# A change to a kernel

A Trainium2 kernel in raw Bass. Each change is traced through the code before it is run; then its result is given, and at the end why.

## The inputs

From the reference program:

~~~python
kernel_name = 'mk_decoder_preln_d1_seqx_r8_f31f26'
~~~

The reference program's inputs, by name, type and shape:

~~~text
x: float32 [16, 128, 128]
ctx_512: float32 [16, 128, 64]
L0_attn_A_log: float32 [128, 16]
L0_attn_D_param: float32 [128]
L0_attn_Wd: float32 [128, 128]
L0_attn_bd: float32 [128]
L0_attn_WB: float32 [128, 16]
L0_attn_bB: float32 [16]
L0_attn_WC: float32 [128, 16]
L0_attn_bC: float32 [16]
L0_attn_Wr: float32 [128, 4]
L0_attn_br: float32 [4]
L0_attn_up_w: float32 [4, 128, 512]
L0_attn_up_b: float32 [4, 512]
L0_attn_down_w: float32 [4, 512, 128]
L0_attn_down_b: float32 [4, 128]
L0_attn_ln_w: float32 [128]
L0_attn_ln_b: float32 [128]
L0_xattn_Wq: float32 [128, 128]
L0_xattn_bq: float32 [128]
L0_xattn_Wk: float32 [64, 128]
L0_xattn_bk: float32 [128]
L0_xattn_Wv: float32 [64, 128]
L0_xattn_bv: float32 [128]
L0_ffn_wg: float32 [128, 8]
L0_ffn_fc1_w: float32 [8, 512, 128]
L0_ffn_fc1_b: float32 [8, 512]
L0_ffn_fc2_w: float32 [8, 512, 128]
L0_ffn_fc2_b: float32 [8, 128]
L0_ffn_ln_gamma: float32 [128]
L0_ffn_ln_beta: float32 [128]
~~~

## The kernel

This version passes the check below. Parts that the changes do not touch are left out, as marked.

~~~python
from contextlib import ExitStack
import concourse.bass as bass
from concourse import mybir
ALU = mybir.AluOpType
ACT = mybir.ActivationFunctionType
AX = mybir.AxisListType
F32 = mybir.dt.float32
BF16 = mybir.dt.bfloat16
U32 = mybir.dt.uint32
I32 = mybir.dt.int32
P = 128
TILES = 16
GT = 4
PG = TILES // GT
GW = GT * P
SIZES = (4, 4, 4, 4)
G = len(SIZES)
START = [sum(SIZES[:g]) for g in range(G)]
TOKENS = TILES * P
NS = 16
UNITS = G * NS
CTXD = 64
E1 = 4
E2 = 8
FT = 4
HID = FT * P
NROW = 2 * NS + 1
CAP = 2 * int(1.25 * ((TOKENS + E2 - 1) // E2))
CT = CAP // P
SLOTS = E2 * CAP
LATE = SIZES[-1] * P
EARLY = CAP - LATE
EARLY_TOKENS = TOKENS - LATE
LT = LATE // P
LATE0 = E2 * EARLY
EQ = LATE0 // GW
QN = SLOTS // GW
ROW = P + 1
NOWHERE = 0x7F000000
EPS = 1e-5
GATE_EPS = 1.1920929e-07
CLIP_DB = 2.0
CLIP_H = 100.0
LOW = -3.0e38
C_UPB, C_FCB, C_BD, C_D, C_BQ, C_BK = 0, 16, 48, 49, 50, 51
NVEC = 52
A_RING, A_BATCH, HC_RING, H_RING = 8, 4, 3, 3
def tiles_of(g):
    return range(START[g], START[g] + SIZES[g])
def downs(g, e):
    return 4 * START[g] + e * SIZES[g]
PRE = [[NS * (p - 1) + step for step in (*range(15), 17)] for p in range(PG)]
KV = [[27, 28, 30], [43, 44, 46], [51, 53, 54], [58, 62, 63]]
ATT = [
    {"DVE": {0: 38, 2: 40, 3: 41, 4: 42, 9: 47, 13: 51, 14: 52, 17: 55, 19: 57, 22: 60},
# ... lines 56 to 71 left out
PLACES = {1: 75, 2: 86, 3: 102}
FIRSTS = [75, 75, 76, 76, 77, 77, 78, 78, 86, 86, 87, 87, 102, 102, 102, 102]
SECONDS_SLOT = 87
SECONDS = [88] * 2 + [90] * 8 + [95] * 2
EARLY_SLOT = 101
HERE = (2, 3)
LAST_SLOT = 103
FC = [7 + e for e in range(E2)]
def pre_at(k, step):
    return next((p for p in range(PG) if PRE[p][step] == k), None)
def mix_at(k, step):
    g, r = divmod(k - NS - 1 - step, NS)
    return g if r == 0 and 0 <= g < G else None
def kv_at(k, step):
    return next((g for g in range(G) if KV[g][step] == k), None)
def att_at(k, step, engine):
    return next((g for g in range(G) if ATT[g][engine][step] == k), None)
def counted(g):
    return range(0, START[2]) if g == 1 else tiles_of(g)
def count_at(k, step, engine):
    g = att_at(k, step, engine)
    return None if g == 0 else g
def places_at(k):
    return next((g for g in PLACES if PLACES[g] == k), None)
FIRST_SLOT = PRE[0][0]
def decoder_layer(nc, x, ctx, A_log, D_param, Wd, bd, WB, bB, WC, bC, Wr, br, up_w, up_b, down_w,
                  down_b, ln_w, ln_b, Wq, bq, Wk, bk, Wv, bv, wg, fc1_w, fc1_b, fc2_w, fc2_b,
                  ln_gamma, ln_beta, out):
    with ExitStack() as st:
        def sb(name, shape, dt=F32):
            return st.enter_context(nc.sbuf_tensor(name, shape, dt))
        def sem(name):
            return st.enter_context(nc.semaphore(name))
        x_tok = sb("x_tok", [P, TILES, P])
        xrow = sb("xrow", [P, TILES, ROW])
        xn = xrow[:, :, 0:P]
# ... lines 108 to 114 left out
        bcm = sb("bcm", [P, GT, NROW])
# ... lines 116 to 137 left out
        xe_early = sb("xe_early", [P, E2, ROW])
        xe_tok = sb("xe_tok", [P, 2, LT, ROW])
        xe_flat = w2[:].rearrange("p e t d -> p (e t d)")
        xeT = xe_flat[:, 0:2 * LATE].rearrange("p (b n) -> p b n", b=2)
        xeT_early = xe_flat[:, 2 * LATE:2 * LATE + LATE0]
        yslot = sb("yslot", [P, 2, GW])
        first_y = yD[:, :].rearrange("p (i d) -> p i d", d=P)
        second_y = xT[:, :].rearrange("p (i d) -> p i d", d=P)
        blank = yslot[:].rearrange("p b n -> p (b n)")[:, 0:GT * ROW].rearrange("p (j n) -> p j n", n=ROW)
# ... lines 147 to 161 left out
        slots_in = nc.dram_tensor("slots_in", [SLOTS, ROW], F32)
        y_rows = nc.dram_tensor("y_rows", [2 * TOKENS, P], F32)
# ... lines 164 to 169 left out
        ident = sb("ident", [P, P])
# ... lines 171 to 223 left out
        bank = [st.enter_context(nc.psum_tensor(f"bank{i}", [P, GW], F32)) for i in range(8)]
        C_BANK, MIX_BANK, DOWN_BANK, ATT_BANK = 1, 2, 5, 7
        PRE_BANK = MIX_BANK
        B_BANKS = (0, 3)
        UP_BANKS = (4, 6)
        EARLY_BANKS = (DOWN_BANK, MIX_BANK)
        def row_bank(p):
            return PRE_BANK if p else DOWN_BANK
# ... lines 232 to 234 left out
        dve_done = sem("dve_done")
# ... lines 236 to 241 left out
        u_done, w_done = sem("u_done"), sem("w_done")
        relu_done, delta_done = sem("relu_done"), sem("delta_done")
        acc_done = sem("acc_done")
        biased = {w: sem(f"biased{w}") for w in (1, 3, 4)}
        cols_ps, cols_done, A_exp = sem("cols_ps"), sem("cols_done"), sem("A_exp")
        xT_ps = [sem(f"xT_ps{k}") for k in range(3)]
        xT_done = [sem(f"xT_done{k}") for k in range(3)]
        z_ps, bc_ps, sp_exp, sp_ln = sem("z_ps"), sem("bc_ps"), sem("sp_exp"), sem("sp_ln")
# ... lines 250 to 252 left out
        a_done, B_ps, C_ps, y_started, summed = sem("a_done"), sem("B_ps"), sem("C_ps"), sem("y_started"), sem("summed")
# ... lines 254 to 273 left out
        N_CONST = 13
        at = {}
        def quad(t, p):
            return t[:, p * GW:(p + 1) * GW]
        def quads(p):
            return slice(p * GT, (p + 1) * GT)
        def width(g):
            return SIZES[g] * P
        def grp(t, g):
            return t[:, START[g] * P:START[g] * P + width(g)]
        def gsl(g):
            return slice(START[g], START[g] + SIZES[g])
        def csl(g):
            return slice(counted(g).start, counted(g).stop)
        def pre_of(g):
            return START[g] // GT
        def count_bank(g):
            return ATT_BANK if g < G - 2 else C_BANK
        def drive_of(k):
            return bank[B_BANKS[k % 2]][:, 0:width(k // NS)]
        def state_of(k):
            return h[:, k % H_RING, 0:width(k // NS)]
        def decay_of(k):
            return a[:, k % A_RING, 0:SIZES[k // NS], :]
        def read_of(k):
            return hc[:, k % HC_RING, 0:width(k // NS)]
        def tiles3(t):
            return t.rearrange("p (j n) -> p j n", n=P)
        def wait_normed(engine, k, g):
            if ("normed", k, g) in at:
                engine.wait_ge(dve_done, at["normed", k, g])
            else:
                engine.wait_ge(normed[k], g + 1 if k else g)
        @block.vector
        def _(v):
            n = [0]
            def do(ins):
                ins.then_inc(dve_done, 1)
                n[0] += 1
                return n[0]
            def link(ins):
                v.wait_ge(dve_done, do(ins))
            def ln_stats(src, sl, g, k):
                for i in range(sl.start, sl.stop):
                    do(v.bn_stats(stats[:, i, :], src[:, i, :]))
                v.wait_ge(dve_done, n[0])
                for i in range(sl.start, sl.stop):
                    do(v.bn_aggr(mv[:, i, :], stats[:, i, :]))
                v.wait_ge(dve_done, n[0])
                root_input(sl, k, g)
# ... lines 324 to 372 left out
            def split_rows(g):
                v.wait_ge(bc_ps, g + 1)
                v.wait_ge(ld_w, 16 * N_W)
                if g:
                    v.wait_ge(rows_ps, g)
                link(v.tensor_tensor(bcm[:, :, 0:2 * NS],
                                     bank[row_bank(g)][:, 0:GT * 2 * NS].rearrange("p (j s) -> p j s", j=GT),
                                     bbc_b[:].unsqueeze(1).to_broadcast([P, GT, 2 * NS]), ALU.add))
                at["bc", g] = n[0]
                link(v.tensor_reduce(bcm[:, :, 2 * NS], bcm[:, :, 0:NS], AX.X, ALU.max,
                                     apply_absolute_value=True))
                at["bcmax", g] = n[0]
            def first_rows():
                v.wait_ge(rows_ps, 1)
                do(v.tensor_copy(rows[:, 0, :], bank[row_bank(0)][0:3 * NROW, 0:GW // 2].bitcast(BF16)))
                at["rows", 0] = n[0]
# ... lines 389 to 419 left out
            def decide(g):
                v.wait_ge(worst_ps, g + 1)
                link(v.tensor_reduce(worst[:, g:g + 1], bank[PRE_BANK][0:1, 0:P], AX.X, ALU.max))
                at["worst", g] = n[0]
                link(v.tensor_scalar(flags[:, g:g + 1], worst[:, g:g + 1], CLIP_H * 0.999, None, ALU.is_gt))
            def drive(k):
                g = k // NS
                v.wait_ge(B_ps, k + 1)
                v.wait_ge(u_done, pre_of(g) + 1)
                do(v.tensor_tensor(drive_of(k), drive_of(k), grp(u, g), ALU.mult))
                at["b", k] = n[0]
            def scan(k, clipped):
                v.wait_ge(dve_done, at["b", k])
                v.wait_ge(a_done, k + 1)
                if k >= H_RING:
                    v.wait_ge(dve_done, at["hc", k - H_RING])
# ... lines 436 to 636 left out
                v.wait_ge(dve_done, n[0])
            def around(k):
                for e in range(E1):
                    if (g := mix_at(k, 4 * e + 9)) is not None:
                        add_expert(g, e)
                if k == PRE[0][0]:
                    v.wait_ge(ld_x[0], 16)
                    ln_stats(x_tok, quads(0), 0, 0)
                    center_here(0, 0, quads(0), xn, x_tok)
                if k == PRE[0][1]:
                    decays()
                    v.wait_ge(ld_x[1], 16)
                    ln_stats(x_tok, quads(1), 1, 0)
                if (g := pre_at(k, 5)) is not None:
                    split_rows(g)
                    if g == 0:
                        for p in range(2, PG):
                            v.wait_ge(ld_x[p], 16)
                        ln_stats(x_tok, slice(2 * GT, TILES), 2, 0)
                        first_rows()
                if (g := pre_at(k, 11)) is not None:
                    bound_drive(g)
                if (g := pre_at(k, 12)) is not None:
                    bound_state(g)
                if (g := pre_at(k, 14)) is not None:
                    decide(g)
                if (g := mix_at(k, 1)) is not None:
                    route_first(g)
                if (g := mix_at(k, 4)) is not None:
                    gate_first(g)
                if (g := att_at(k, 0, "DVE")) is not None:
                    v.wait_ge(dve_done, at["acc", g, E1 - 1])
# ... lines 669 to 709 left out
            link(v.tensor_scalar(home[:], iota8[:], float(LATE), float(LATE0), ALU.mult, ALU.add))
            for k in range(FIRST_SLOT, 0):
                slot(k)
            drive(0)
            def units_of(p):
                return range(NS * p, NS * (p + 1) if p < PG - 1 else UNITS)
            def scan_groups(p):
# ... lines 717 to 862 left out
        def _(pool):
# ... lines 864 to 899 left out
            def add_bias(sl, w):
                pool.tensor_tensor(x_tok[:, sl, :], x_tok[:, sl, :],
                                   affine[:, w, :].unsqueeze(1).to_broadcast([P, sl.stop - sl.start, P]), ALU.add
                                   ).then_inc(biased[w], 1)
            roots = [0]
            def inverse_root(sl, g, k):
                pool.wait_ge(dve_done, at["stats", k, g])
                root = pool.tensor_tensor(rstd[:, sl], vpe[:, sl], nhalf[:, 0:sl.stop - sl.start], ALU.pow)
                if (k, g) == (0, 0) or k in (1, 2, 3) and g in HERE:
                    root.then_inc(rstd_done[k], 1)
                    return
                root.then_inc(root_done, 1)
                roots[0] += 1
                pool.wait_ge(root_done, roots[0])
                pool.tensor_tensor(nmr[:, sl], nmr[:, sl], rstd[:, sl], ALU.mult).then_inc(rstd_done[k], 1)
            def split_rows(g):
                def part(r, src):
                    return pool.tensor_copy(parts[:, :, r * NROW:(r + 1) * NROW], src[:])
                def rest(dst, src, r):
                    return pool.tensor_tensor(dst[:], src[:], parts[:, :, r * NROW:(r + 1) * NROW], ALU.subtract)
                pool.wait_ge(dve_done, at["bcmax", g])
                part(0, bcm).then_inc(split_step, 1)
                pool.wait_ge(split_step, 4 * g + 1)
                rest(rem, bcm, 0).then_inc(split_step, 1)
                pool.wait_ge(split_step, 4 * g + 2)
                part(1, rem).then_inc(split_step, 1)
                pool.wait_ge(split_step, 4 * g + 3)
                rest(bcm, rem, 1).then_inc(split_step, 1)
                pool.wait_ge(split_step, 4 * g + 4)
                part(2, bcm).then_inc(parts_done, 1)
# ... lines 930 to 938 left out
                    pool.wait_ge(summed, k)
                pool.wait_ge(dve_done, at["hc", k])
                pool.tensor_tensor(grp(yD, g), grp(yD, g), read_of(k), ALU.add).then_inc(summed, 1)
            for k in range(FIRST_SLOT, LAST_SLOT + 1):
                if 0 <= k - 1 < UNITS:
                    add_state(k - 1)
                if k == PRE[0][0]:
                    inverse_root(quads(0), 0, 0)
                if k == PRE[0][1]:
                    inverse_root(quads(1), 1, 0)
                if (g := pre_at(k, 5)) is not None:
                    split_rows(g)
                    if g == 0:
                        inverse_root(slice(2 * GT, TILES), 2, 0)
                if (g := pre_at(k, 15)) is not None:
                    wait_normed(pool, 0, g)
                    pool.wait_ge(ld_affine, 16 * N_AFFINE)
                    add_bias(quads(g), 1)
                if (g := pre_at(k, 7)) is not None and g:
                    pool.wait_ge(sp_ln, g + 1)
                    pool.wait_ge(relu_done, g + 1)
                    pool.tensor_tensor(quad(delta, g), quad(delta, g), z1[:], ALU.add).then_inc(delta_done, 1)
                if (g := pre_at(k, 8)) is not None:
                    pool.wait_ge(delta_done, g + 1)
                    pool.wait_ge(xT_done[0], g + 1)
                    pool.tensor_tensor(quad(u, g), quad(delta, g), quad(xT, g), ALU.mult).then_inc(u_done, 1)
                if (g := pre_at(k, 11)) is not None and g:
                    pool.wait_ge(dve_done, at["boundmax", g])
                    pool.wait_ge(absx_done, g + 1)
                    pool.tensor_tensor(z2[:], z2[:], absx[:], ALU.mult).then_inc(w_done, 1)
# ... lines 969 to 1017 left out
        def _(act):
# ... lines 1019 to 1030 left out
            def turn(k, g, dst, b):
                act.wait_ge(xT_ps[k], g + 1)
                act.activation(dst, bank[b][:, 0:dst.shape[-1]], ACT.Copy).then_inc(xT_done[k], 1)
            def decay(k):
                g, s = k // NS, k % NS
                if s == 0:
                    act.wait_ge(delta_done, pre_of(g) + 1)
                if k >= A_RING:
                    act.wait_ge(dve_done, at["h", k - A_RING])
                act.activation(decay_of(k)[:, :, 1:P], tiles3(grp(delta, g))[:, :, 1:P], ACT.Exp,
                               scale=A_sb[:, s:s + 1]).then_inc(a_done, 1)
            def normalize(k, g, sl, dst, src):
                act.wait_ge(rstd_done[k], min(g, 2) + 1 if k == 0 else g + 1)
                for i in range(sl.start, sl.stop):
                    ins = act.activation(dst[:, i, :], src[:, i, :], ACT.Identity, bias=nmr[:, i:i + 1],
                                         scale=rstd[:, i:i + 1])
                ins.then_inc(normed[k], 1)
            def exp_scores(g, k):
                sl = csl(g) if k else gsl(g)
                act.wait_ge(dve_done, at["dif", k, g])
                act.activation(ex[:, k, sl, :], dif[:, k, sl, :], ACT.Exp).then_inc(ex_done[k], 1)
# ... lines 1052 to 1056 left out
                    act.wait_ge(dn_ps, downs((m - 2) // E1, (m - 2) % E1 + 1))
                act.activation(hid[:, m % 2, f, 0:width(g)], bank[UP_BANKS[f % 2]][:, 0:width(g)], ACT.Silu,
                               bias=cols[:, C_UPB + i:C_UPB + i + 1]).then_inc(hid_done, 1)
            for k in range(FIRST_SLOT, LAST_SLOT + 1):
                if (g := pre_at(k, 1)) is not None and g:
                    normalize(0, g, quads(g), xn, x_tok)
                if (g := att_at(k, 1, "ACT")) is not None and g not in HERE:
                    normalize(1, g, gsl(g), acc, acc)
                if (g := att_at(k, 4, "ACT")) is not None and g not in HERE:
                    normalize(2, g, gsl(g), xn, x_tok)
                if (g := att_at(k, 14, "ACT")) is not None and g not in HERE:
                    normalize(3, g, gsl(g), xn, x_tok)
                if (g := pre_at(k, 4)) is not None:
                    act.wait_ge(sp_exp, 2 * g + 1)
                    act.activation(z0[:], z0[:], ACT.Exp, scale=-1.0).then_inc(sp_exp, 1)
                if (g := mix_at(k, 3)) is not None:
                    exp_scores(g, 0)
                if (g := pre_at(k, 11)) is not None:
                    if g:
                        act.wait_ge(dve_done, at["hbound", g - 1])
                    act.wait_ge(delta_done, g + 1)
# ... lines 1078 to 1084 left out
                                       ).then_inc(p_done if j == SIZES[g] - 1 else p_step, 1)
                if (g := count_at(k, 18, "ACT")) is not None:
                    exp_scores(g, 1)
                if k % A_BATCH == 0:
                    for i in range(k + A_BATCH, k + 2 * A_BATCH):
                        if 0 <= i < UNITS:
                            decay(i)
                if (g := pre_at(k, 4)) is not None:
                    act.wait_ge(sp_exp, 2 * g + 2)
                    if g:
                        act.wait_ge(dve_done, at["bound", g - 1])
                    act.activation(z1[:], z0[:], ACT.Ln, bias=1.0).then_inc(sp_ln, 1)
                if (g := pre_at(k, 7)) is not None:
                    act.wait_ge(xT_done[0], g + 1)
                    act.activation(quad(yD, g), quad(xT, g), ACT.Copy, scale=cols[:, C_D:C_D + 1]
                                   ).then_inc(y_started, 1)
                if (g := pre_at(k, 2)) is not None:
                    turn(0, g, quad(xT, g), PRE_BANK)
                if (g := pre_at(k, 3)) is not None:
                    act.wait_ge(z_ps, g + 1)
                    if g:
                        if g > 1:
# ... lines 1107 to 1110 left out
                                   bias=cols[:, C_BD:C_BD + 1]).then_inc(sp_exp, 1)
                    act.activation(quad(delta, g), bank[MIX_BANK][:], ACT.Relu,
                                   bias=cols[:, C_BD:C_BD + 1]).then_inc(relu_done, 1)
                if (g := pre_at(k, 7)) is not None and g:
                    act.wait_ge(rows_ps, g + 1)
                    if g >= 2:
                        act.wait_ge(summed, NS * (g - 1))
                    act.activation(rows[:, g % 2, :], bank[PRE_BANK][0:3 * NROW, 0:GW // 2].bitcast(BF16),
                                   ACT.Copy).then_inc(rows_done, 1)
                if (g := pre_at(k, 6)) is not None:
                    act.wait_ge(sp_ln, g + 1)
                    act.activation(absx[:], quad(xT, g), ACT.Abs).then_inc(absx_done, 1)
                if (e := next((e for e in range(E2) if FC[e] == k), None)) is not None:
                    act.wait_ge(fcT_ps, e + 1)
                    act.activation(fc1T[:, e, :], bank[ATT_BANK][:], ACT.Copy).then_inc(fcT_done, 1)
                if (g := mix_at(k, 6)) is not None:
                    act.wait_ge(gT_ps, g + 1)
                    act.activation(gT[:, 0:width(g)], bank[MIX_BANK][0:8, 0:width(g)], ACT.Copy).then_inc(gT_done, 1)
                if (g := mix_at(k, 8)) is not None:
                    act.wait_ge(init_ps, g + 1)
                    act.activation(acc[:, gsl(g), :], tiles3(bank[MIX_BANK][:, 0:width(g)]), ACT.Copy).then_inc(init_done, 1)
                if (g := kv_at(k, 0)) is not None:
# ... lines 1133 to 1152 left out
                if (g := att_at(k, 15, "ACT")) is not None:
                    turn(2, g, grp(xT, g), ATT_BANK)
                for i in range(E1 * FT):
                    if (g := mix_at(k, i)) is not None:
                        silu(g, i)
            for h2 in range(EQ):
                act.wait_ge(early_ps, h2 + 1)
# ... lines 1160 to 1199 left out
        def _(pe):
# ... lines 1201 to 1204 left out
            def claim(b, reader):
                if read[b]:
                    pe.wait_ge(*read[b])
                read[b] = reader
                return bank[b]
# ... lines 1210 to 1220 left out
            def send_B(k):
                if k >= 2:
                    pe.wait_ge(dve_done, at["h", k - 2])
                broadcast_row(B_BANKS[k % 2], k % NS, k // NS, B_ps)
            def send_C(k):
                if k:
                    pe.wait_ge(dve_done, at["hc", k - 1])
                broadcast_row(C_BANK, NS + k % NS, k // NS, C_ps)
            def broadcast_row(b, row, g, done):
                p = pre_of(g)
                at_col = START[g] * P - p * GW
                wait_rows(p)
                pe.matmul(bank[b][:, 0:width(g)], selid[:, row:row + 1].to_broadcast([3 * NROW, P]),
                          rows[:, p % 2, at_col:at_col + width(g)],
                          start=True, stop=True).then_inc(done, 1)
# ... lines 1236 to 1249 left out
                                    w2[:, e, f, :], start=(f == 0), stop=(f == FT - 1))
                ins.then_inc(dn_ps, 1)
            def around(k):
                if (g := pre_at(k, 2)) is not None:
                    turn_xn(0, g, quads(g), PRE_BANK)
                if (g := pre_at(k, 3)) is not None:
                    o = claim(MIX_BANK, (relu_done, g + 1))
                    pe.wait_ge(ld_w, 16 * N_W)
                    pe.wait_ge(xT_done[0], g + 1)
                    pe.matmul(o[:], wd_sb[:], quad(xT, g), start=True, stop=True).then_inc(z_ps, 1)
                if (g := pre_at(k, 4)) is not None:
                    o = claim(row_bank(g), (dve_done, at["bc", g]))
                    for j in range(GT):
                        i = g * GT + j
                        ins = pe.matmul(o[:, j * 2 * NS:(j + 1) * 2 * NS], xT[:, i * P:(i + 1) * P], wbc_sb[:],
                                        start=True, stop=True)
                    ins.then_inc(bc_ps, 1)
                if (g := pre_at(k, 7)) is not None:
                    o = claim(row_bank(g), (rows_done, g) if g else (dve_done, at["rows", 0]))
                    pe.wait_ge(parts_done, g + 1)
                    for j in range(GT):
                        ins = pe.transpose(o[0:3 * NROW, j * P // 2:(j + 1) * P // 2].bitcast(BF16),
                                           parts[:, j, :], ident_bf[:])
                    ins.then_inc(rows_ps, 1)
                if (g := pre_at(k, 10)) is not None:
                    o = claim(PRE_BANK, (dve_done, at["bmax", g]))
                    wait_rows(g)
                    pe.matmul(o[:], selid[:, NROW - 1:NROW].to_broadcast([3 * NROW, P]), rows[:, g % 2, :],
                              start=True, stop=True).then_inc(bmax_ps, 1)
                if (g := pre_at(k, 13)) is not None:
                    o = claim(PRE_BANK, (dve_done, at["worst", g]))
                    pe.wait_ge(dve_done, at["bound", g])
                    pe.transpose(o[0:1, 0:P], bound[:, g:g + 1], ident[:]).then_inc(worst_ps, 1)
                if (e := next((e for e in range(E2) if FC[e] == k), None)) is not None:
                    o = claim(ATT_BANK, (fcT_done, e + 1))
                    pe.wait_ge(ld_fc, 16 * N_FC)
                    for f in range(FT):
                        ins = pe.transpose(o[:, f * P:(f + 1) * P], fc1raw[:, e, f, :], ident[:])
                    ins.then_inc(fcT_ps, 1)
                if k >= 0:
                    around_attention(k)
                    around_mixture(k)
            def next_up(k):
                for i in range(E1 * FT):
                    if (g := mix_at(k, i)) is not None:
                        if i == 0:
                            pe.wait_ge(ld_moe1, 16 * N_MOE1)
                            pe.wait_ge(summed, NS * (g + 1))
                        up(g, i)
            def around_mixture(k):
                if (g := mix_at(k, 0)) is not None:
                    o = claim(MIX_BANK, (dve_done, at["lg", 0, g]))
                    pe.wait_ge(ld_w2, 16 * N_W2)
                    for j in range(SIZES[g]):
                        i = START[g] + j
                        if j == 0:
                            pe.wait_ge(summed, NS * (g + 1))
                        ins = pe.matmul(o[:, j * E1:(j + 1) * E1], yD[:, i * P:(i + 1) * P], wr_sb[:],
                                        start=True, stop=True)
                    ins.then_inc(lg_ps[0], 1)
                if (g := mix_at(k, 6)) is not None:
                    o = claim(MIX_BANK, (gT_done, g + 1))
                    pe.wait_ge(dve_done, at["gate", g])
                    for j in range(SIZES[g]):
                        ins = pe.transpose(o[0:8, j * P:(j + 1) * P], gate[:, START[g] + j, :], ident[:])
                    ins.then_inc(gT_ps, 1)
                for half in range(2):
                    if (g := mix_at(k, 7 + half)) is None:
                        continue
                    o = bank[MIX_BANK] if half else claim(MIX_BANK, (init_done, g + 1))
                    if half == 0:
                        pe.wait_ge(gT_done, g + 1)
                    for j in range(half * SIZES[g] // 2, (half + 1) * SIZES[g] // 2):
                        i = START[g] + j
                        pe.matmul(o[:, j * P:(j + 1) * P], yD[:, i * P:(i + 1) * P], ident[:],
                                  start=True, stop=False)
                        ins = pe.matmul(o[:, j * P:(j + 1) * P], gT[:, j * P:(j + 1) * P], bias1[:],
                                        start=False, stop=True)
                    if half:
                        ins.then_inc(init_ps, 1)
                for e in range(E1):
                    for j in range(GT):
                        if (g := mix_at(k, 4 * e + 5 + j)) is not None and j < SIZES[g]:
                            down(g, e, j)
            def turn_early():
                pe.wait_ge(ld_early, 16)
# ... lines 1336 to 1400 left out
                    pe.matmul(o[:, nc_:2 * nc_], ones_bf[:], oh_bf[:, :, csl(g), :], start=True,
                              stop=True).then_inc(cum_ps, 1)
            for k in range(FIRST_SLOT, LAST_SLOT + 1):
                if k == 0:
                    send_B(0)
                    send_B(1)
                    send_C(0)
                if 0 <= k and k + 2 < UNITS:
                    send_B(k + 2)
                around(k)
                if k >= 0:
                    next_up(k + 1)
                if 0 <= k and k + 1 < UNITS:
                    send_C(k + 1)
            def early_down(e):
                pe.wait_ge(hid1_done, FT * (e + 1))
                if e == GT:
# ... lines 1418 to 1496 left out
_INS = ['x', 'ctx_512', 'L0_attn_A_log', 'L0_attn_D_param', 'L0_attn_Wd', 'L0_attn_bd', 'L0_attn_WB',
# ... lines 1498 to 1502 left out
def kernel(**inputs):
# ... lines 1504 to 1509 left out
    for name in _INS:
        arr = _np.ascontiguousarray(inputs[name])
        arrays[f"in_{name}_dram"] = arr
        args.append(nc.dram_tensor(f"in_{name}_dram", arr.shape, _mybir.dt.from_np(arr.dtype),
                                   kind="ExternalInput").ap())
    args.append(nc.dram_tensor("out_0_dram", (TILES, P, P), F32, kind="ExternalOutput").ap())
# ... lines 1516 to 1519 left out
~~~

## The check

Each version is built for the chip and then run in the instruction-level simulator with its race detector on. The run must end, and the outputs must be finite and agree with the reference within bounds. A version can fail by a data race, a semaphore race, a deadlock, NaN or inf, wrong values, a read of memory that it has not written, or a refusal by the build. The simulator fills memory that was never written with NaN and refuses most reads of bytes that still belong to an earlier tile. The race detector takes semaphore waits and drains, with what follows from them, as order. Queue order serves between TensorE's matmuls and transposes, except in the row-tile case below; on another engine it does not order a compute instruction's write after an earlier compute instruction's read, whatever the distance. It also counts as data races, when nothing orders them, two engines on one PSUM bank and 32-partition quadrant, reads included; two matmuls from different row tiles of one tiling mode into one bank and quadrant; and two Pool instructions in which different Q7 cores both read or both write the same 16 partitions, the cores being counted from each operand's start partition. A wait on an engine's compute instruction covers its earlier compute instructions. Most reads of SBUF or PSUM bytes last written under another tensor's name are refused, padding included.

## Change 1, to the kernel above

~~~diff
--- before.py
+++ after.py
@@ -49,7 +49,38 @@
     return range(START[g], START[g] + SIZES[g])
 def downs(g, e):
     return 4 * START[g] + e * SIZES[g]
-PRE = [[NS * (p - 1) + step for step in (*range(15), 17)] for p in range(PG)]
+PRE = [
+    {"DVE": {5: -11, 11: -5, 12: -4, 14: -2, 0: -16},
+     "POOL": {5: -11, 7: -9, 8: -8, 11: -5, 15: 1},
+     "ACT": {1: -15, 2: -14, 3: -13, 4: -12, 6: -10, 7: -9, 9: -7, 11: -5},
+     "PE": {2: -14, 3: -13, 4: -12, 7: -9, 9: -7, 10: -6, 12: -4, 13: -3}},
+    {"DVE": {5: 5, 11: 11, 12: 12, 14: 14, 0: 0},
+     "POOL": {5: 5, 7: 7, 8: 8, 11: 11, 15: 17},
+     "ACT": {1: 1, 2: 2, 3: 3, 4: 4, 6: 6, 7: 7, 9: 9, 11: 11},
+     "PE": {2: 2, 3: 3, 4: 4, 7: 7, 9: 9, 10: 10, 12: 12, 13: 13}},
+    {"DVE": {5: 21, 11: 27, 12: 28, 14: 30, 0: 16},
+     "POOL": {5: 21, 7: 23, 8: 24, 11: 27, 15: 33},
+     "ACT": {1: 17, 2: 18, 3: 19, 4: 20, 6: 22, 7: 23, 9: 25, 11: 27},
+     "PE": {2: 18, 3: 19, 4: 20, 7: 23, 9: 25, 10: 26, 12: 28, 13: 29}},
+    {"DVE": {5: 37, 11: 43, 12: 44, 14: 46, 0: 32},
+     "POOL": {5: 37, 7: 39, 8: 40, 11: 43, 15: 49},
+     "ACT": {1: 33, 2: 34, 3: 35, 4: 36, 6: 38, 7: 39, 9: 41, 11: 43},
+     "PE": {2: 34, 3: 35, 4: 36, 7: 39, 9: 41, 10: 42, 12: 44, 13: 45}},
+]
+MIX = [
+    {"DVE": {1: 18, 4: 21},
+     "ACT": {3: 20, 6: 23, 8: 25},
+     "PE": {0: 17, 6: 23, 7: 24, 8: 25}},
+    {"DVE": {1: 34, 4: 37},
+     "ACT": {3: 36, 6: 39, 8: 41},
+     "PE": {0: 33, 6: 39, 7: 40, 8: 41}},
+    {"DVE": {1: 50, 4: 53},
+     "ACT": {3: 52, 6: 55, 8: 57},
+     "PE": {0: 49, 6: 55, 7: 56, 8: 57}},
+    {"DVE": {1: 66, 4: 69},
+     "ACT": {3: 68, 6: 71, 8: 73},
+     "PE": {0: 65, 6: 71, 7: 72, 8: 73}},
+]
 KV = [[27, 28, 30], [43, 44, 46], [51, 53, 54], [58, 62, 63]]
 ATT = [
     {"DVE": {0: 38, 2: 40, 3: 41, 4: 42, 9: 47, 13: 51, 14: 52, 17: 55, 19: 57, 22: 60},
@@ -74,14 +105,19 @@
 SECONDS_SLOT = 87
 SECONDS = [88] * 2 + [90] * 8 + [95] * 2
 EARLY_SLOT = 101
+DRIVER = "VVPPPPPPVPPPPPPP" + "VPVPVPVPVPVPVPVP" * 3
+DIAG = [k - 4 for k in range(64)]
 HERE = (2, 3)
 LAST_SLOT = 103
-FC = [7 + e for e in range(E2)]
-def pre_at(k, step):
-    return next((p for p in range(PG) if PRE[p][step] == k), None)
-def mix_at(k, step):
+FC = [7, 8, 9, 10, 11, 12, 13, 14]
+DECAYS = [-4, 0, 4, 8, 12, 16, 20, 24, 28, 32, 36, 40, 44, 48, 52, 56]
+def pre_at(k, step, engine):
+    return next((p for p in range(PG) if PRE[p][engine][step] == k), None)
+def expert_at(k, step):
     g, r = divmod(k - NS - 1 - step, NS)
     return g if r == 0 and 0 <= g < G else None
+def mix_at(k, step, engine):
+    return next((g for g in range(G) if MIX[g][engine][step] == k), None)
 def kv_at(k, step):
     return next((g for g in range(G) if KV[g][step] == k), None)
 def att_at(k, step, engine):
@@ -93,7 +129,9 @@
     return None if g == 0 else g
 def places_at(k):
     return next((g for g in PLACES if PLACES[g] == k), None)
-FIRST_SLOT = PRE[0][0]
+FIRST_SLOT = -NS
+def made(engine, k):
+    return DRIVER[:k + 1].count(engine)
 def decoder_layer(nc, x, ctx, A_log, D_param, Wd, bd, WB, bB, WC, bC, Wr, br, up_w, up_b, down_w,
                   down_b, ln_w, ln_b, Wq, bq, Wk, bk, Wv, bv, wg, fc1_w, fc1_b, fc2_w, fc2_b,
                   ln_gamma, ln_beta, out):
@@ -140,6 +178,9 @@
         xe_flat = w2[:].rearrange("p e t d -> p (e t d)")
         xeT = xe_flat[:, 0:2 * LATE].rearrange("p (b n) -> p b n", b=2)
         xeT_early = xe_flat[:, 2 * LATE:2 * LATE + LATE0]
+        diag_early = xe_early[:].rearrange("p e d -> p (e d)")
+        diag_late = xe_tok[:].rearrange("p b j d -> p b (j d)")
+        btok = sb("btok", [P, 2, GT, NS])
         yslot = sb("yslot", [P, 2, GW])
         first_y = yD[:, :].rearrange("p (i d) -> p i d", d=P)
         second_y = xT[:, :].rearrange("p (i d) -> p i d", d=P)
@@ -243,6 +284,8 @@
         relu_done, delta_done = sem("relu_done"), sem("delta_done")
         acc_done = sem("acc_done")
         biased = {w: sem(f"biased{w}") for w in (1, 3, 4)}
+        btok_done, uT_ps, utok_done = sem("btok_done"), sem("uT_ps"), sem("utok_done")
+        spread = {"P": sem("spread_P"), "A": sem("spread_A")}
         cols_ps, cols_done, A_exp = sem("cols_ps"), sem("cols_done"), sem("A_exp")
         xT_ps = [sem(f"xT_ps{k}") for k in range(3)]
         xT_done = [sem(f"xT_done{k}") for k in range(3)]
@@ -291,6 +334,17 @@
             return ATT_BANK if g < G - 2 else C_BANK
         def drive_of(k):
             return bank[B_BANKS[k % 2]][:, 0:width(k // NS)]
+        def diag_no(k):
+            return k - DRIVER[:k].count("V")
+        def diag_of(k):
+            r = diag_no(k) % 4
+            flat = diag_late[:, r - 2, 0:GW] if r >= 2 else diag_early[:, r * GW:(r + 1) * GW]
+            return tiles3(flat)
+        def diag_free(engine, k):
+            if diag_no(k) >= 4:
+                last = next(q for q in range(k) if DRIVER[q] != "V" and diag_no(q) == diag_no(k) - 4)
+                engine.wait_ge(B_ps, last + 1)
+            engine.wait_ge(btok_done, k // NS + 1)
         def state_of(k):
             return h[:, k % H_RING, 0:width(k // NS)]
         def decay_of(k):
@@ -424,12 +478,17 @@
                 link(v.tensor_scalar(flags[:, g:g + 1], worst[:, g:g + 1], CLIP_H * 0.999, None, ALU.is_gt))
             def drive(k):
                 g = k // NS
+                if DRIVER[k] != "V":
+                    return
                 v.wait_ge(B_ps, k + 1)
                 v.wait_ge(u_done, pre_of(g) + 1)
                 do(v.tensor_tensor(drive_of(k), drive_of(k), grp(u, g), ALU.mult))
                 at["b", k] = n[0]
             def scan(k, clipped):
-                v.wait_ge(dve_done, at["b", k])
+                if DRIVER[k] == "V":
+                    v.wait_ge(dve_done, at["b", k])
+                else:
+                    v.wait_ge(B_ps, k + 1)
                 v.wait_ge(a_done, k + 1)
                 if k >= H_RING:
                     v.wait_ge(dve_done, at["hc", k - H_RING])
@@ -637,32 +696,34 @@
                 v.wait_ge(dve_done, n[0])
             def around(k):
                 for e in range(E1):
-                    if (g := mix_at(k, 4 * e + 9)) is not None:
+                    if (g := expert_at(k, 4 * e + 9)) is not None:
                         add_expert(g, e)
-                if k == PRE[0][0]:
+                if k == FIRST_SLOT:
                     v.wait_ge(ld_x[0], 16)
                     ln_stats(x_tok, quads(0), 0, 0)
                     center_here(0, 0, quads(0), xn, x_tok)
-                if k == PRE[0][1]:
+                if k == FIRST_SLOT + 1:
                     decays()
                     v.wait_ge(ld_x[1], 16)
                     ln_stats(x_tok, quads(1), 1, 0)
-                if (g := pre_at(k, 5)) is not None:
+                if (g := pre_at(k, 5, "DVE")) is not None:
                     split_rows(g)
                     if g == 0:
                         for p in range(2, PG):
                             v.wait_ge(ld_x[p], 16)
                         ln_stats(x_tok, slice(2 * GT, TILES), 2, 0)
                         first_rows()
-                if (g := pre_at(k, 11)) is not None:
+                if (g := pre_at(k, 11, "DVE")) is not None:
                     bound_drive(g)
-                if (g := pre_at(k, 12)) is not None:
+                if (g := pre_at(k, 12, "DVE")) is not None:
                     bound_state(g)
-                if (g := pre_at(k, 14)) is not None:
+                if (g := pre_at(k, 14, "DVE")) is not None:
+                    if g == 0:
+                        drive(0)
                     decide(g)
-                if (g := mix_at(k, 1)) is not None:
+                if (g := mix_at(k, 1, "DVE")) is not None:
                     route_first(g)
-                if (g := mix_at(k, 4)) is not None:
+                if (g := mix_at(k, 4, "DVE")) is not None:
                     gate_first(g)
                 if (g := att_at(k, 0, "DVE")) is not None:
                     v.wait_ge(dve_done, at["acc", g, E1 - 1])
@@ -710,7 +771,6 @@
             link(v.tensor_scalar(home[:], iota8[:], float(LATE), float(LATE0), ALU.mult, ALU.add))
             for k in range(FIRST_SLOT, 0):
                 slot(k)
-            drive(0)
             def units_of(p):
                 return range(NS * p, NS * (p + 1) if p < PG - 1 else UNITS)
             def scan_groups(p):
@@ -918,6 +978,9 @@
                 def rest(dst, src, r):
                     return pool.tensor_tensor(dst[:], src[:], parts[:, :, r * NROW:(r + 1) * NROW], ALU.subtract)
                 pool.wait_ge(dve_done, at["bcmax", g])
+                if g >= 2:
+                    pool.wait_ge(B_ps, NS * (g - 1))
+                pool.tensor_copy(btok[:, g % 2, :, :], bcm[:, :, 0:NS]).then_inc(btok_done, 1)
                 part(0, bcm).then_inc(split_step, 1)
                 pool.wait_ge(split_step, 4 * g + 1)
                 rest(rem, bcm, 0).then_inc(split_step, 1)
@@ -939,30 +1002,38 @@
                     pool.wait_ge(summed, k)
                 pool.wait_ge(dve_done, at["hc", k])
                 pool.tensor_tensor(grp(yD, g), grp(yD, g), read_of(k), ALU.add).then_inc(summed, 1)
+            def spread_B(k):
+                g, s = k // NS, k % NS
+                diag_free(pool, k)
+                pool.tensor_tensor(diag_of(k), ident[:].unsqueeze(1).to_broadcast([P, GT, P]),
+                                   btok[:, g % 2, :, s].unsqueeze(2).to_broadcast([P, GT, P]), ALU.mult
+                                   ).then_inc(spread["P"], 1)
             for k in range(FIRST_SLOT, LAST_SLOT + 1):
                 if 0 <= k - 1 < UNITS:
                     add_state(k - 1)
-                if k == PRE[0][0]:
+                for q in (q for q in range(UNITS) if DIAG[q] == k and DRIVER[q] == "P"):
+                    spread_B(q)
+                if k == FIRST_SLOT:
                     inverse_root(quads(0), 0, 0)
-                if k == PRE[0][1]:
+                if k == FIRST_SLOT + 1:
                     inverse_root(quads(1), 1, 0)
-                if (g := pre_at(k, 5)) is not None:
+                if (g := pre_at(k, 5, "POOL")) is not None:
                     split_rows(g)
                     if g == 0:
                         inverse_root(slice(2 * GT, TILES), 2, 0)
-                if (g := pre_at(k, 15)) is not None:
+                if (g := pre_at(k, 15, "POOL")) is not None:
                     wait_normed(pool, 0, g)
                     pool.wait_ge(ld_affine, 16 * N_AFFINE)
                     add_bias(quads(g), 1)
-                if (g := pre_at(k, 7)) is not None and g:
+                if (g := pre_at(k, 7, "POOL")) is not None and g:
                     pool.wait_ge(sp_ln, g + 1)
                     pool.wait_ge(relu_done, g + 1)
                     pool.tensor_tensor(quad(delta, g), quad(delta, g), z1[:], ALU.add).then_inc(delta_done, 1)
-                if (g := pre_at(k, 8)) is not None:
+                if (g := pre_at(k, 8, "POOL")) is not None:
                     pool.wait_ge(delta_done, g + 1)
                     pool.wait_ge(xT_done[0], g + 1)
                     pool.tensor_tensor(quad(u, g), quad(delta, g), quad(xT, g), ALU.mult).then_inc(u_done, 1)
-                if (g := pre_at(k, 11)) is not None and g:
+                if (g := pre_at(k, 11, "POOL")) is not None and g:
                     pool.wait_ge(dve_done, at["boundmax", g])
                     pool.wait_ge(absx_done, g + 1)
                     pool.tensor_tensor(z2[:], z2[:], absx[:], ALU.mult).then_inc(w_done, 1)
@@ -1057,8 +1128,14 @@
                     act.wait_ge(dn_ps, downs((m - 2) // E1, (m - 2) % E1 + 1))
                 act.activation(hid[:, m % 2, f, 0:width(g)], bank[UP_BANKS[f % 2]][:, 0:width(g)], ACT.Silu,
                                bias=cols[:, C_UPB + i:C_UPB + i + 1]).then_inc(hid_done, 1)
+            def spread_B(k):
+                g, s = k // NS, k % NS
+                diag_free(act, k)
+                for j in range(GT):
+                    ins = act.activation(diag_of(k)[:, j, :], ident[:], ACT.Copy, scale=btok[:, g % 2, j, s:s + 1])
+                ins.then_inc(spread["A"], 1)
             for k in range(FIRST_SLOT, LAST_SLOT + 1):
-                if (g := pre_at(k, 1)) is not None and g:
+                if (g := pre_at(k, 1, "ACT")) is not None and g:
                     normalize(0, g, quads(g), xn, x_tok)
                 if (g := att_at(k, 1, "ACT")) is not None and g not in HERE:
                     normalize(1, g, gsl(g), acc, acc)
@@ -1066,12 +1143,12 @@
                     normalize(2, g, gsl(g), xn, x_tok)
                 if (g := att_at(k, 14, "ACT")) is not None and g not in HERE:
                     normalize(3, g, gsl(g), xn, x_tok)
-                if (g := pre_at(k, 4)) is not None:
+                if (g := pre_at(k, 4, "ACT")) is not None:
                     act.wait_ge(sp_exp, 2 * g + 1)
                     act.activation(z0[:], z0[:], ACT.Exp, scale=-1.0).then_inc(sp_exp, 1)
-                if (g := mix_at(k, 3)) is not None:
+                if (g := mix_at(k, 3, "ACT")) is not None:
                     exp_scores(g, 0)
-                if (g := pre_at(k, 11)) is not None:
+                if (g := pre_at(k, 11, "ACT")) is not None:
                     if g:
                         act.wait_ge(dve_done, at["hbound", g - 1])
                     act.wait_ge(delta_done, g + 1)
@@ -1085,22 +1162,21 @@
                                        ).then_inc(p_done if j == SIZES[g] - 1 else p_step, 1)
                 if (g := count_at(k, 18, "ACT")) is not None:
                     exp_scores(g, 1)
-                if k % A_BATCH == 0:
-                    for i in range(k + A_BATCH, k + 2 * A_BATCH):
-                        if 0 <= i < UNITS:
-                            decay(i)
-                if (g := pre_at(k, 4)) is not None:
+                for j in (j for j in range(UNITS // A_BATCH) if DECAYS[j] == k):
+                    for i in range(A_BATCH * j, A_BATCH * (j + 1)):
+                        decay(i)
+                if (g := pre_at(k, 4, "ACT")) is not None:
                     act.wait_ge(sp_exp, 2 * g + 2)
                     if g:
                         act.wait_ge(dve_done, at["bound", g - 1])
                     act.activation(z1[:], z0[:], ACT.Ln, bias=1.0).then_inc(sp_ln, 1)
-                if (g := pre_at(k, 7)) is not None:
+                if (g := pre_at(k, 7, "ACT")) is not None:
                     act.wait_ge(xT_done[0], g + 1)
                     act.activation(quad(yD, g), quad(xT, g), ACT.Copy, scale=cols[:, C_D:C_D + 1]
                                    ).then_inc(y_started, 1)
-                if (g := pre_at(k, 2)) is not None:
+                if (g := pre_at(k, 2, "ACT")) is not None:
                     turn(0, g, quad(xT, g), PRE_BANK)
-                if (g := pre_at(k, 3)) is not None:
+                if (g := pre_at(k, 3, "ACT")) is not None:
                     act.wait_ge(z_ps, g + 1)
                     if g:
                         if g > 1:
@@ -1111,22 +1187,27 @@
                                    bias=cols[:, C_BD:C_BD + 1]).then_inc(sp_exp, 1)
                     act.activation(quad(delta, g), bank[MIX_BANK][:], ACT.Relu,
                                    bias=cols[:, C_BD:C_BD + 1]).then_inc(relu_done, 1)
-                if (g := pre_at(k, 7)) is not None and g:
+                if (g := pre_at(k, 7, "ACT")) is not None and g:
                     act.wait_ge(rows_ps, g + 1)
                     if g >= 2:
                         act.wait_ge(summed, NS * (g - 1))
                     act.activation(rows[:, g % 2, :], bank[PRE_BANK][0:3 * NROW, 0:GW // 2].bitcast(BF16),
                                    ACT.Copy).then_inc(rows_done, 1)
-                if (g := pre_at(k, 6)) is not None:
+                for q in (q for q in range(UNITS) if DIAG[q] == k and DRIVER[q] == "A"):
+                    spread_B(q)
+                if (g := pre_at(k, 9, "ACT")) is not None:
+                    act.wait_ge(uT_ps, g + 1)
+                    act.activation(xn[:, quads(g), :], tiles3(bank[PRE_BANK][:]), ACT.Copy).then_inc(utok_done, 1)
+                if (g := pre_at(k, 6, "ACT")) is not None:
                     act.wait_ge(sp_ln, g + 1)
                     act.activation(absx[:], quad(xT, g), ACT.Abs).then_inc(absx_done, 1)
                 if (e := next((e for e in range(E2) if FC[e] == k), None)) is not None:
                     act.wait_ge(fcT_ps, e + 1)
                     act.activation(fc1T[:, e, :], bank[ATT_BANK][:], ACT.Copy).then_inc(fcT_done, 1)
-                if (g := mix_at(k, 6)) is not None:
+                if (g := mix_at(k, 6, "ACT")) is not None:
                     act.wait_ge(gT_ps, g + 1)
                     act.activation(gT[:, 0:width(g)], bank[MIX_BANK][0:8, 0:width(g)], ACT.Copy).then_inc(gT_done, 1)
-                if (g := mix_at(k, 8)) is not None:
+                if (g := mix_at(k, 8, "ACT")) is not None:
                     act.wait_ge(init_ps, g + 1)
                     act.activation(acc[:, gsl(g), :], tiles3(bank[MIX_BANK][:, 0:width(g)]), ACT.Copy).then_inc(init_done, 1)
                 if (g := kv_at(k, 0)) is not None:
@@ -1153,7 +1234,7 @@
                 if (g := att_at(k, 15, "ACT")) is not None:
                     turn(2, g, grp(xT, g), ATT_BANK)
                 for i in range(E1 * FT):
-                    if (g := mix_at(k, i)) is not None:
+                    if (g := expert_at(k, i)) is not None:
                         silu(g, i)
             for h2 in range(EQ):
                 act.wait_ge(early_ps, h2 + 1)
@@ -1221,7 +1302,16 @@
             def send_B(k):
                 if k >= 2:
                     pe.wait_ge(dve_done, at["h", k - 2])
-                broadcast_row(B_BANKS[k % 2], k % NS, k // NS, B_ps)
+                if DRIVER[k] == "V":
+                    broadcast_row(B_BANKS[k % 2], k % NS, k // NS, B_ps)
+                    return
+                g = k // NS
+                pe.wait_ge(utok_done, g + 1)
+                pe.wait_ge(spread[DRIVER[k]], made(DRIVER[k], k))
+                for j in range(GT):
+                    ins = pe.matmul(bank[B_BANKS[k % 2]][:, j * P:(j + 1) * P], xn[:, START[g] + j, :],
+                                    diag_of(k)[:, j, :], start=True, stop=True)
+                ins.then_inc(B_ps, 1)
             def send_C(k):
                 if k:
                     pe.wait_ge(dve_done, at["hc", k - 1])
@@ -1250,33 +1340,40 @@
                                     w2[:, e, f, :], start=(f == 0), stop=(f == FT - 1))
                 ins.then_inc(dn_ps, 1)
             def around(k):
-                if (g := pre_at(k, 2)) is not None:
+                if (g := pre_at(k, 2, "PE")) is not None:
                     turn_xn(0, g, quads(g), PRE_BANK)
-                if (g := pre_at(k, 3)) is not None:
+                if (g := pre_at(k, 3, "PE")) is not None:
                     o = claim(MIX_BANK, (relu_done, g + 1))
                     pe.wait_ge(ld_w, 16 * N_W)
                     pe.wait_ge(xT_done[0], g + 1)
                     pe.matmul(o[:], wd_sb[:], quad(xT, g), start=True, stop=True).then_inc(z_ps, 1)
-                if (g := pre_at(k, 4)) is not None:
+                if (g := pre_at(k, 4, "PE")) is not None:
                     o = claim(row_bank(g), (dve_done, at["bc", g]))
                     for j in range(GT):
                         i = g * GT + j
                         ins = pe.matmul(o[:, j * 2 * NS:(j + 1) * 2 * NS], xT[:, i * P:(i + 1) * P], wbc_sb[:],
                                         start=True, stop=True)
                     ins.then_inc(bc_ps, 1)
-                if (g := pre_at(k, 7)) is not None:
+                if (g := pre_at(k, 7, "PE")) is not None:
                     o = claim(row_bank(g), (rows_done, g) if g else (dve_done, at["rows", 0]))
                     pe.wait_ge(parts_done, g + 1)
                     for j in range(GT):
                         ins = pe.transpose(o[0:3 * NROW, j * P // 2:(j + 1) * P // 2].bitcast(BF16),
                                            parts[:, j, :], ident_bf[:])
                     ins.then_inc(rows_ps, 1)
-                if (g := pre_at(k, 10)) is not None:
+                if (g := pre_at(k, 9, "PE")) is not None:
+                    o = claim(PRE_BANK, (utok_done, g + 1))
+                    pe.wait_ge(u_done, g + 1)
+                    for j in range(GT):
+                        i = g * GT + j
+                        ins = pe.transpose(o[:, j * P:(j + 1) * P], u[:, i * P:(i + 1) * P], ident[:])
+                    ins.then_inc(uT_ps, 1)
+                if (g := pre_at(k, 10, "PE")) is not None:
                     o = claim(PRE_BANK, (dve_done, at["bmax", g]))
                     wait_rows(g)
                     pe.matmul(o[:], selid[:, NROW - 1:NROW].to_broadcast([3 * NROW, P]), rows[:, g % 2, :],
                               start=True, stop=True).then_inc(bmax_ps, 1)
-                if (g := pre_at(k, 13)) is not None:
+                if (g := pre_at(k, 13, "PE")) is not None:
                     o = claim(PRE_BANK, (dve_done, at["worst", g]))
                     pe.wait_ge(dve_done, at["bound", g])
                     pe.transpose(o[0:1, 0:P], bound[:, g:g + 1], ident[:]).then_inc(worst_ps, 1)
@@ -1291,13 +1388,13 @@
                     around_mixture(k)
             def next_up(k):
                 for i in range(E1 * FT):
-                    if (g := mix_at(k, i)) is not None:
+                    if (g := expert_at(k, i)) is not None:
                         if i == 0:
                             pe.wait_ge(ld_moe1, 16 * N_MOE1)
                             pe.wait_ge(summed, NS * (g + 1))
                         up(g, i)
             def around_mixture(k):
-                if (g := mix_at(k, 0)) is not None:
+                if (g := mix_at(k, 0, "PE")) is not None:
                     o = claim(MIX_BANK, (dve_done, at["lg", 0, g]))
                     pe.wait_ge(ld_w2, 16 * N_W2)
                     for j in range(SIZES[g]):
@@ -1307,14 +1404,14 @@
                         ins = pe.matmul(o[:, j * E1:(j + 1) * E1], yD[:, i * P:(i + 1) * P], wr_sb[:],
                                         start=True, stop=True)
                     ins.then_inc(lg_ps[0], 1)
-                if (g := mix_at(k, 6)) is not None:
+                if (g := mix_at(k, 6, "PE")) is not None:
                     o = claim(MIX_BANK, (gT_done, g + 1))
                     pe.wait_ge(dve_done, at["gate", g])
                     for j in range(SIZES[g]):
                         ins = pe.transpose(o[0:8, j * P:(j + 1) * P], gate[:, START[g] + j, :], ident[:])
                     ins.then_inc(gT_ps, 1)
                 for half in range(2):
-                    if (g := mix_at(k, 7 + half)) is None:
+                    if (g := mix_at(k, 7 + half, "PE")) is None:
                         continue
                     o = bank[MIX_BANK] if half else claim(MIX_BANK, (init_done, g + 1))
                     if half == 0:
@@ -1329,7 +1426,7 @@
                         ins.then_inc(init_ps, 1)
                 for e in range(E1):
                     for j in range(GT):
-                        if (g := mix_at(k, 4 * e + 5 + j)) is not None and j < SIZES[g]:
+                        if (g := expert_at(k, 4 * e + 5 + j)) is not None and j < SIZES[g]:
                             down(g, e, j)
             def turn_early():
                 pe.wait_ge(ld_early, 16)
@@ -1401,17 +1498,17 @@
                     pe.matmul(o[:, nc_:2 * nc_], ones_bf[:], oh_bf[:, :, csl(g), :], start=True,
                               stop=True).then_inc(cum_ps, 1)
             for k in range(FIRST_SLOT, LAST_SLOT + 1):
-                if k == 0:
+                if k == PRE[0]["PE"][12]:
                     send_B(0)
                     send_B(1)
                     send_C(0)
                 if 0 <= k and k + 2 < UNITS:
                     send_B(k + 2)
+                if 0 < k < UNITS:
+                    send_C(k)
                 around(k)
                 if k >= 0:
                     next_up(k + 1)
-                if 0 <= k and k + 1 < UNITS:
-                    send_C(k + 1)
             def early_down(e):
                 pe.wait_ge(hid1_done, FT * (e + 1))
                 if e == GT:
~~~

### Trace

1. The diff in order.
 - `PRE` becomes per-engine slot tables with a new step 9 for ACT and PE. `MIX` is a new table.
 - `DRIVER`, `DIAG` and `DECAYS` are new; `FC` is written out. `pre_at` and `mix_at` take an engine, and `expert_at` keeps the old formula. `FIRST_SLOT = -NS`; `made` is new.
 - Views `diag_early`, `diag_late` over `xe_early`, `xe_tok`; buffer `btok`; semaphores `btok_done`, `uT_ps`, `utok_done`, `spread`.
 - Helpers `diag_no`, `diag_of`, `diag_free`.
 - DVE: `drive` returns early for units not marked "V"; `scan` then waits on `B_ps`; `drive(0)` moves into step 14 of group 0.
 - Pool: `btok` copy in `split_rows`; `spread_B`; renamed lookups.
 - ACT: its own `spread_B`; decays by table; step 9 copies bank 2 to `xn`.
 - PE: `send_B` gets a diagonal-matmul form; step 9 transposes `u` into `PRE_BANK`; the first sends move to slot -4; `send_C` moves; the mixture uses `MIX` and `expert_at`.

2. Do the tables keep the old slots? The old step s of p was 16(p-1)+s, with step 15 at +17. PRE[0] step 5 gives -11, PRE[1] step 13 gives 13, PRE[2] step 10 gives 26, and PRE[3] step 15 gives 49; all are as listed. The old mix slot was 17+16g+step: g=0 gives 17, 18, 20, 21, 23, 24, 25, as in `MIX`. `DECAYS[j]` = -4+4j matches the old batches (k=-4 made units 0..3, k=56 made 60..63). Only step 9 is new: slots -7, 9, 25, 41.

3. Do the diagonals fit their views? `CAP` = 640, `LATE` = 512, `LT` = 4. `xe_early` has 8*129 = 1032 columns, of which two pieces of 512 use 1024. `xe_tok` has 4*129 = 516 per b, of which 512 are used. The names belong to the same tensors, so no read crosses names. The only new storage is `btok`, 2*4*16*4 = 512 bytes per partition.

4. Is the diagonal arithmetic right? lhsT is `xn[:, START[g]+j, :]`, holding u by token and channel. rhs is `ident` times B of the token. So out[channel, n] = u[n, channel]*B[n], which is what `drive` computed. Operands are fp32 in SBUF and each output piece is 128 columns inside one bank. The Pool `tensor_tensor` touches SBUF only, as the Trainium skill requires of GpSimd.

5. Does the diagonal ring race? `DRIVER` has 16+48 = 64 letters and no "A", so ACT's `spread_B` never runs. Unit 2 has `diag_no` 0 and is spread at slot -2; unit 6 has `diag_no` 4, `last` = 2, and waits for `B_ps` 3. That matmul itself waited `spread["P"]` for `made("P", 2)` = 1, so the reuse is ordered both ways. Unit 63 is spread at slot 59 and waits on the unit eight back, 55, in the alternating part. Pool emits units in ascending order, so the counts agree with `made`.

6. Can the `btok` copy be overtaken? `rest(bcm, rem, 1)` overwrites `bcm` after waiting `split_step` 4g+3, whose producer follows the copy on Pool, and a wait covers earlier instructions of the engine. For g=2, `pool.wait_ge(B_ps, 16)` covers every spread from `btok[:, 0]`; PE sends B(15) at slot 13, before Pool's slot 21. The new copy adds nothing to `split_step`, so its 4 per group hold.

7. Is overwriting `xn` at ACT step 9 safe against PE's `turn_xn(0, g, ...)`? `uT_ps` follows `u_done`, which waited `xT_done[0]`, which waited the transposes that read `xn`. Closed for that reader. The bodies of `turn_xn` and of several later readers are left out.

8. Do the moved sends stall? B(0), B(1) and C(0) at slot -4 need `wait_rows(0)`, produced around slot -9. `drive(0)` at DVE slot -2 needs `B_ps` 1 and `u_done` 1, from PE slot -4 and Pool slot -8. Later, `send_B(k+2)` waits `("h", k)`, and C(k) follows in the same slot. As far as printed, h of k needs B(k) and not C(k), so no cycle shows. The rest of `scan` is left out.

9. Does step 9 disturb bank 2? `PRE_BANK = MIX_BANK` = 2. Each `claim` first waits for the reader left by the previous claim: `if read[b]: pe.wait_ge(*read[b])`. For g=0, slot -7, the preceding bank-2 claim shown is z at slot -13; step 4 and step 7 of group 0 use bank 5. The wait is for `relu_done` 1, which ACT supplies. For g=1, slot 9, the preceding one is step 7 at slot 7, with `(rows_done, 1)`, supplied by ACT in slot 7. Both pass.

10. For g=2 the step falls in slot 25. What did slot 24 leave? `MIX[0]["PE"][7]` = 24, so the mixture's first half runs `claim(MIX_BANK, (init_done, g + 1))` with g=0, making `read[2]` = `(init_done, 1)`. It writes columns 0..255 and does not increment `init_ps`, since only `if half:` does. After it in slot 24 come `down`, whose bank is `DOWN_BANK` by name with its body partly omitted, and `next_up`, which fills the up banks.

11. Slot 25 begins with `send_B(27)` and `send_C(25)`, on banks 3 and 1. Then `around(25)` runs: steps 2, 3, 4 and 7 do not match 25, and `pre_at(25, 9, "PE")` is 2. So `claim(PRE_BANK, (utok_done, 3))` emits `pe.wait_ge(init_done, 1)`. The second mixture half (`MIX[0]["PE"][8]` = 25) stands later, in `around_mixture`, called at the end of `around`.

12. Can `init_done` reach 1 before that? Its increment is in ACT's `mix_at(k, 8, "ACT")`, behind `act.wait_ge(init_ps, g + 1)`. `init_ps` 1 comes from the second half's last matmul, on PE after the blocked wait. PE waits for ACT, and ACT waits for a later PE instruction. The old code had no bank-2 claim between slot 24's half and slot 25's half; step 10 came at 26. Nothing printed breaks the cycle, and it does not depend on timing.

13. Remaining place: slot 41 has the same shape, with `PRE[3]` step 9 at 41 between `MIX[1]` 40 and 41. It repeats the cycle but is never reached.

14. Weighing: diagonals, `btok`, the moved sends and the tables close on printed waits. The new transpose of `u` splits the mixture's two-part fill of bank 2 and waits for a reader that cannot start until the fill ends. This is certain on every schedule, from group 2's step 9. The forecast is a hang with PE held on `init_done`.

Verdict before the run: it deadlocks (chance of passing: 3 in 100).

### Result

The version deadlocked.

~~~text
DeadlockException: Deadlock detected!
simulate(): machine quiescent with 8 timeline(s) still parked — deadlock:
  Core 0: PE waits for ACT, ACT waits for PE.
  The program has branches, so an instruction said to be still to come may never run.
  Core 0: PE is stuck at I-14032 (EventSemaphore, just before kernel.py:1369): init_done (Sem181) is 0 and must be >= 1. ACT I-13043 (Activation, kernel.py:1212) would add 1, but comes 1 instruction after I-13041, where ACT is stuck; 3 more instructions would add to it.
  Core 0: ACT is stuck at I-13041 (Activation, kernel.py:1200): uT_ps (Sem138) is 2 and must be >= 3. PE I-14036 (Matmult, kernel.py:1369) would add 1, but comes 4 instructions after I-14032, where PE is stuck; 1 more instruction would add to it.
  Core 0: SP is stuck at I-12047 (DMACopy, kernel.py:901): up_ps (Sem182) is 9 and must be >= 64. PE I-14047 (Matmult, kernel.py:1331) would add 1, but comes 13 instructions after I-14032, where PE is stuck; 54 more instructions would add to it.
  Core 0: DVE is stuck at I-466 (EventSemaphore, just before kernel.py:576): dn_ps (Sem184) is 3 and must be >= 4. PE I-14045 (Matmult, kernel.py:1339) would add 1, but comes 12 instructions after I-14032, where PE is stuck; 60 more instructions would add to it.
  Core 0: PL is stuck at I-12329 (TensorTensor, kernel.py:1004): dve_done (Sem112) is 145 and must be >= 152. DVE I-467 (TensorScalarPtr, kernel.py:576) would add 1, but comes 1 instruction after I-466, where DVE is stuck; 1671 more instru
~~~

## Trying a fix

Steps 10 to 12 found this: PE's `init_done` wait of 1 precedes the second mixture half; the message adds that ACT lacks `uT_ps` 3. Step 13 names the group 3 twin. The fix moves both engines' step 9 out of slots 25 and 41; 26 and 42 follow the halves and precede step 10.

~~~diff
--- before.py
+++ after.py
@@ -61,10 +61,10 @@
     {"DVE": {5: 21, 11: 27, 12: 28, 14: 30, 0: 16},
      "POOL": {5: 21, 7: 23, 8: 24, 11: 27, 15: 33},
-     "ACT": {1: 17, 2: 18, 3: 19, 4: 20, 6: 22, 7: 23, 9: 25, 11: 27},
-     "PE": {2: 18, 3: 19, 4: 20, 7: 23, 9: 25, 10: 26, 12: 28, 13: 29}},
+     "ACT": {1: 17, 2: 18, 3: 19, 4: 20, 6: 22, 7: 23, 9: 26, 11: 27},
+     "PE": {2: 18, 3: 19, 4: 20, 7: 23, 9: 26, 10: 26, 12: 28, 13: 29}},
     {"DVE": {5: 37, 11: 43, 12: 44, 14: 46, 0: 32},
      "POOL": {5: 37, 7: 39, 8: 40, 11: 43, 15: 49},
-     "ACT": {1: 33, 2: 34, 3: 35, 4: 36, 6: 38, 7: 39, 9: 41, 11: 43},
-     "PE": {2: 34, 3: 35, 4: 36, 7: 39, 9: 41, 10: 42, 12: 44, 13: 45}},
+     "ACT": {1: 33, 2: 34, 3: 35, 4: 36, 6: 38, 7: 39, 9: 42, 11: 43},
+     "PE": {2: 34, 3: 35, 4: 36, 7: 39, 9: 42, 10: 42, 12: 44, 13: 45}},
 ]
 MIX = [
~~~

At slot 26 the claim waits for `init_done` 1, whose ACT copy stands in slot 25, after both halves. Slot 42 repeats this with 2. Step 9 still precedes step 10 and the first diagonal sends, units 33 and 49, at slots 31 and 47. Counts and space stay unchanged. A later rewrite of `xn` in left-out attention code could still race with the diagonal matmuls, so some risk remains. Chance of passing: 76 in 100.

The patched version passed the check.

The run confirms that both moves together remove the hang; it tested neither alone, so the group 3 hunk is not proven by itself, and the patched version was not run on a chip. The patch cures the fault and keeps the transpose, diagonals and `btok`. It gives up the slot of separation from step 10. Another place to mend, which was not run, is within slots 25 and 41: step 9 after the second half on PE, and after the copy that increments `init_done` on ACT.

## Why change 1 failed

The rule is the code's own: a queue blocked on a wait cannot issue the later instruction that satisfies it. Before the change the same split fill and `claim` were protected by placement: the next claim of the bank, step 10, came one slot after the second half. A chip would hang too; the Trainium skill lists unsatisfiable semaphore waits as a cause (not run).

The trace in hindsight. Steps 9 to 12 decided it, and the cause is right. Step 12 is incomplete: it puts ACT behind `init_ps`, while the message, and not steps 10 to 12, shows ACT stopped one instruction earlier at `uT_ps` 2 of 3; both waits lie on PE work behind I-14032. Step 13's repeat at slots 40 and 41 is real in the printed tables, and the patched version moves that step to 42. Steps 7, 8 and 10 leaned partly on left-out bodies (`turn_xn`, `scan`, `down`). The patched version keeps the ring, `btok` and moved sends of steps 5, 6 and 8, so the check accepts them.

To carry over. When a new claim of a shared PSUM bank is scheduled, check that it does not fall between the parts of a fill whose reader is registered at the first part but released only by the last. Include claims made under another name for the same bank. Check the reader's queue as well: the reader of the new claim must not stand there before the reader of the old fill when the new claim waits for that older reader.
